# A change to a kernel

A Trainium2 kernel in raw Bass. Each change is traced through the code before it is run; then its result is given, and at the end why.

## The inputs

The reference program's inputs, by name, type and shape:

~~~text
x: float32 [8, 256, 256]
ctx_1024: float32 [8, 77, 256]
mask_BxSxS2_ik0: int32 [8, 256, 77]
mask_Bx1xSxS2_ff0: float32 [8, 1, 256, 77]
L0_attn_Wq: float32 [256, 1024]
L0_attn_Wk: float32 [256, 1024]
L0_attn_Wv: float32 [256, 1024]
L0_attn_Wo: float32 [1024, 256]
L0_xattn_Wq: float32 [256, 256]
L0_xattn_bq: float32 [256]
L0_xattn_Wk: float32 [256, 256]
L0_xattn_bk: float32 [256]
L0_xattn_Wv: float32 [256, 256]
L0_xattn_bv: float32 [256]
L0_xattn_Wo: float32 [256, 256]
L0_xattn_bo: float32 [256]
L0_ffn_router_w: float32 [8, 256]
L0_ffn_W1: float32 [8, 256, 1024]
L0_ffn_b1: float32 [8, 1024]
L0_ffn_W2: float32 [8, 1024, 256]
L0_ffn_b2: float32 [8, 256]
L1_attn_W_in: float32 [1024, 256]
L1_attn_conv_w: float32 [512, 1, 4]
L1_attn_conv_b: float32 [512]
L1_attn_W_g: float32 [1024, 512]
L1_attn_b_g: float32 [1024]
L1_attn_forget_base: float32 [512]
L1_attn_W_out: float32 [256, 512]
L1_xattn_w_q: float32 [256, 256]
L1_xattn_b_q: float32 [256]
L1_xattn_w_k: float32 [256, 256]
L1_xattn_b_k: float32 [256]
L1_xattn_w_v: float32 [256, 256]
L1_xattn_b_v: float32 [256]
L1_xattn_w_o: float32 [256, 256]
L1_xattn_b_o: float32 [256]
L1_ffn_w1: float32 [1024, 256]
L1_ffn_b1: float32 [1024]
L1_ffn_w2: float32 [256, 1024]
L1_ffn_b2: float32 [256]
~~~

## The kernel

This version passes the check below. Parts that the changes do not touch are left out, as marked.

~~~python
from contextlib import ExitStack
import numpy as np
import concourse.bass as bass
from concourse import mybir
F32 = mybir.dt.float32
F16 = mybir.dt.float16
BF16 = mybir.dt.bfloat16
I32 = mybir.dt.int32
ALU = mybir.AluOpType
ACT = mybir.ActivationFunctionType
AX = mybir.AxisListType
P = 128
BATCH, SEQ, DIM = 8, 256, 256
# ... lines 14 to 21 left out
class Ring:
    def __init__(self, steps, first, last, ahead):
        self.steps, self.first, self.last, self.ahead = steps, first, last, ahead
# ... lines 25 to 51 left out
        if first(b) and kind in self.ahead:
# ... lines 53 to 60 left out
    def wait_read(self, engine, free, steps, b):
# ... lines 62 to 65 left out
        for bank, uses in last.items():
            engine.wait_ge(free[bank], uses + 1)
# ... lines 68 to 74 left out
class Norm:
    def __init__(self, ctx, nc, tag, half):
        def sb(name, shape):
            return ctx.enter_context(nc.sbuf_tensor(f"{tag}_{name}", shape, F32))
        def sem(name):
            return ctx.enter_context(nc.semaphore(f"{tag}_{name}"))
# ... lines 81 to 101 left out
    def apply(self, dve, b, t, out):
        dve.wait_ge(self.rstd_ready, b * TPB + t + 1)
        dve.tensor_scalar(out, self.res[:, t], self.mv[:, t, 0:1], self.rstd[:, t],
                          ALU.subtract, ALU.mult).then_inc(self.ln_done, 1)
def first(b):
    return isinstance(b, int) and b == 0
# ... lines 108 to 111 left out
PSCALE = 4096.0
# ... lines 113 to 133 left out
def window_attention(nc, x_dram, xt_dram, wqkv_dram, wo_dram, rope_dram, ident, half, X, next_loads):
    with ExitStack() as ctx:
        def sb(name, shape, dt=F32):
            return ctx.enter_context(nc.sbuf_tensor("wa_" + name, shape, dt))
        def sem(name):
            sems.append(nc.alloc_semaphore("wa_" + name))
            return sems[-1]
        sems = []
        wh = sb("wh", [P, KT_, QKV], F16)
        wl = sb("wl", [P, KT_, QKV], F16)
        wo = sb("wo", [P, HEADS * HD // P, DIM])
        woh = sb("woh", [P, HEADS * HD // P, DIM], F16)
        wol = sb("wol", [P, HEADS * HD // P, DIM], F16)
# ... lines 147 to 149 left out
        xh = sb("xh", [P, 2, KT_, SEQ], F16)
        xl = sb("xl", [P, 2, KT_, SEQ], F16)
# ... lines 152 to 154 left out
        vh = [sb(f"vh{k}", [P, TPB, HEADS, HD + 1], F16) for k in range(2)]
        vl = [sb(f"vl{k}", [P, TPB, HEADS, HD + 1], F16) for k in range(2)]
        probs = [sb(f"probs{k}", [P, 2, SEQ]) for k in range(4)]
        minus_top = sb("minus_top", [P, 2, GH, 2])
        pth = [sb(f"pth{k}", [P, 2 * SEQ], F16) for k in range(4)]
        ptl = [sb(f"ptl{k}", [P, 2 * SEQ], F16) for k in range(4)]
        inv = sb("inv", [P, 2, TPB, 2])
        heads_out = sb("heads_out", [P, TPB, HEADS, HD])
        ht_high = [sb(f"ht_high{k}", [P, HEADS // 2, SEQ], F16) for k in range(2)]
        ht_low = [sb(f"ht_low{k}", [P, HEADS // 2, SEQ], F16) for k in range(2)]
# ... lines 165 to 167 left out
        t_bank = [ctx.enter_context(nc.psum_tensor(f"wa_turned{k}", [P, 512], F32)) for k in range(2)]
# ... lines 169 to 195 left out
        probs_high = sem("probs_high")
        probs_low = sem("probs_low")
# ... lines 198 to 234 left out
        def _(pool):
            identity(pool, ident, consts, 1).then_inc(consts, 1)
# ... lines 237 to 273 left out
        def _(act):
            def split_w(c):
                act.wait_ge(w_loaded[c], 16)
                act.activation(wh[:, :, c * 512:(c + 1) * 512], w_stage(c), ACT.Copy, scale=SCALE).then_inc(w_high, 1)
            def split_x(b, par):
                act.wait_ge(x_loaded[par], 8 * (b - par) + 16)
                act.activation(xh[:, par], x_stage[:, par], ACT.Copy, scale=SCALE).then_inc(x_high, 1)
            def exponential(b, g, i):
# ... lines 282 to 286 left out
                for t in range(TPB):
                    ins = act.activation(probs[2 * (u % 2) + t][:, h, t * WINDOW:t * WINDOW + SPAN],
# ... lines 289 to 291 left out
            def probs_to_high(b, u):
                for h in range(2):
# ... lines 294 to 297 left out
                    act.activation(spans(pth[k][:]), spans(t_bank[h][:]), ACT.Copy, scale=PSCALE).then_inc(probs_high, 1)
            def value(b, par, i, n):
                t, c = divmod(i, 2)
                act.wait_ge(misc_full, n + 1)
                act.activation(vh[par][:, t, 8 * c:8 * c + 8, 0:HD], m_bank[:].rearrange("p (h d) -> p h d", h=8),
                               ACT.Copy, scale=1.0 / SCALE).then_inc(v_high, 1)
            def heads(b, par, i, n):
                act.wait_ge(misc_full, n + 1)
                act.activation(ht_high[par][:, 2 * i:2 * i + 2], m_bank[:].rearrange("p (h q) -> p h q", h=2),
                               ACT.Copy, scale=SCALE).then_inc(heads_high, 1)
            def batch(b, par, before=True, after=True, splits=True):
                for g in range(GROUPS):
# ... lines 310 to 322 left out
                    if first(b) and g == 0:
                        act.wait_ge(wo_loaded, 16)
                        act.activation(woh[:], wo[:], ACT.Copy, scale=SCALE).then_inc(wo_high, 1)
# ... lines 326 to 344 left out
        def _(dve):
            def split_w(c):
                cols = slice(c * 512, (c + 1) * 512)
                dve.wait_ge(w_high, c + 1)
                dve.scalar_tensor_tensor(out=wl[:, :, cols], in0=w_stage(c), scalar=SCALE,
                                         in1=wh[:, :, cols], op0=ALU.mult, op1=ALU.subtract).then_inc(w_low, 1)
            def split_x(b, par):
                dve.wait_ge(x_high, b + 1)
                dve.scalar_tensor_tensor(out=xl[:, par], in0=x_stage[:, par], scalar=SCALE,
                                         in1=xh[:, par], op0=ALU.mult, op1=ALU.subtract).then_inc(x_low, 1)
# ... lines 355 to 367 left out
            def value_low(b, par, i, n):
                t, c = divmod(i, 2)
                dve.wait_ge(v_high, b * 4 + i + 1)
                dve.scalar_tensor_tensor(out=vl[par][:, t, 8 * c:8 * c + 8, 0:HD],
                                         in0=m_bank[:].rearrange("p (h d) -> p h d", h=8), scalar=1.0 / SCALE,
                                         in1=vh[par][:, t, 8 * c:8 * c + 8, 0:HD], op0=ALU.mult,
                                         op1=ALU.subtract).then_inc(misc_free, 1)
# ... lines 375 to 382 left out
            def heads_low(b, par, i):
                dve.wait_ge(heads_high, b * 4 + i + 1)
                dve.scalar_tensor_tensor(out=ht_low[par][:, 2 * i:2 * i + 2], in0=m_bank[:].rearrange("p (h q) -> p h q", h=2),
                                         scalar=SCALE, in1=ht_high[par][:, 2 * i:2 * i + 2], op0=ALU.mult,
                                         op1=ALU.subtract).then_inc(misc_free, 1)
# ... lines 388 to 401 left out
            def probs_rest(b, u):
                for h in range(2):
                    k = 2 * (u % 2) + h
                    dve.wait_ge(probs_high, b * 16 + 2 * u + h + 1)
                    dve.scalar_tensor_tensor(out=spans(ptl[k][:]), in0=spans(t_bank[h][:]), scalar=PSCALE,
                                             in1=spans(pth[k][:]), op0=ALU.mult, op1=ALU.subtract).then_inc(probs_low, 1)
            def batch(b, par, before=True, after=True, splits=True):
                for g in range(GROUPS):
# ... lines 410 to 420 left out
                    probs_rest(b, 2 * g)
# ... lines 422 to 426 left out
                    probs_rest(b, 2 * g + 1)
# ... lines 428 to 435 left out
                    if first(b) and g == 0:
                        dve.wait_ge(wo_high, 1)
                        dve.scalar_tensor_tensor(out=wol[:], in0=wo[:], scalar=SCALE, in1=woh[:], op0=ALU.mult,
                                                 op1=ALU.subtract).then_inc(wo_low, 1)
# ... lines 440 to 444 left out
            for k in range(4):
                dve.memset(probs[k][:], 0.0)
                dve.memset(pth[k][:], 0.0)
                ins = dve.memset(ptl[k][:], 0.0)
# ... lines 449 to 479 left out
        def _(pe):
# ... lines 481 to 519 left out
            def heads(b, i, n):
                misc(n)
                pe.wait_ge(normed, b * 8 + 2 * i + 2)
                for j in range(2):
                    for t in range(TPB):
                        pair = 2 * i + j
                        ins = pe.transpose(m_bank[:, (2 * j + t) * P:(2 * j + t + 1) * P],
                                           heads_out[:, t, 2 * pair:2 * pair + 2].rearrange("p h d -> p (h d)"), ident[:])
# ... lines 528 to 538 left out
            def score(b, par, g):
# ... lines 540 to 547 left out
                for i in range(GH):
                    pe.matmul(s_bank[i][:, 0:2 * SPAN], ident_bf[:], band[:].rearrange("p t s -> p (t s)"),
                              start=True, stop=False, skip_group_check=True)
                for part in range(2):
                    for t in range(TPB):
                        for i in range(GH):
                            rows = slice(FREQS * i, FREQS * (i + 1))
                            ins = pe.matmul(s_bank[i][:, t * SPAN:(t + 1) * SPAN], q[rows, g, part, t * P:(t + 1) * P],
                                            k[rows, g, part, t * WINDOW:t * WINDOW + SPAN], start=False,
                                            stop=(part == 1 and t == TPB - 1), skip_group_check=True)
                ins.then_inc(scores, 1)
            def turn_probs(b, u):
                for h in range(2):
                    pe.wait_ge(exped, GH * (GROUPS * b + u // 2) + 2 * (u % 2) + h + 1)
                    if not (first(b) and u == 0):
                        pe.wait_ge(probs_low, b * 16 + 2 * u + h - 1)
                    for j in range(2):
                        for t in range(TPB):
                            ins = pe.transpose(t_bank[h][:, j * SEQ + t * P:j * SEQ + (t + 1) * P],
                                               probs[2 * (u % 2) + t][:, h, j * P:(j + 1) * P], ident[:])
                    ins.then_inc(probs_t, 1)
            def weigh(b, u, par):
                pe.wait_ge(probs_low, b * 16 + 2 * u + 2)
# ... lines 571 to 574 left out
                for t in range(TPB):
                    for h in range(2):
                        k = 2 * (u % 2) + h
                        n = 0
                        for j in range(2):
                            q = slice(j * SEQ + t * P, j * SEQ + (t + 1) * P)
                            for a, v in ((pth[k], vh[par]), (pth[k], vl[par]), (ptl[k], vh[par])):
# ... lines 582 to 631 left out
CTX = 77
CH, CD = 16, 16
UH = 4
HALF = UH * CD
UNITS = TPB * CH // UH
PAIRS = UNITS // 2
# ... lines 638 to 650 left out
    first=[("key", 0), ("value", 0), ("tokens", 0), ("query", 0)],
# ... lines 652 to 654 left out
class CrossWeights:
    def __init__(self, ctx, nc, tag, additive):
        self.tag, self.additive = tag, additive
        def sb(name, shape, dt=F32):
            return ctx.enter_context(nc.sbuf_tensor(f"{tag}_{name}", shape, dt))
# ... lines 660 to 662 left out
        self.mask = sb("mask", [P, TILES, CTX], F32 if additive else I32)
# ... lines 664 to 667 left out
def cross_attention(nc, weights, ctx_dram, ident, half, X, next_loads=None, table=None):
    tag, additive = weights.tag, weights.additive
    w, bias, rows, mask = weights.w, weights.bias, weights.rows, weights.mask
    with ExitStack() as ctx:
        def sb(name, shape, dt=F32):
            return ctx.enter_context(nc.sbuf_tensor(f"{tag}_{name}", shape, dt))
        def sem(name):
            sems.append(nc.alloc_semaphore(f"{tag}_{name}"))
            return sems[-1]
        sems = []
        context = [sb(f"context{k}", [P, KT_, CTX]) for k in range(2)]
# ... lines 679 to 684 stand in the diff
        km = [sb(f"km{k}", [P, KT_, CH // KT_, CTX]) for k in range(2)]
        v = sb("v", [P, CH, CD])
        vh = [sb(f"vh{k}", [P, CH, CD + 1], F16) for k in range(2)]
        vl = [sb(f"vl{k}", [P, CH, CD + 1], F16) for k in range(2)]
        z = [sb(f"z{k}", [P, 2 * UH, CTX]) for k in range(2)]
        top = sb("top", [P, 2, 2 * UH])
        probs = [sb(f"probs{k}", [P, UH, CTX]) for k in range(2)]
        pth = [sb(f"pth{k}", [P, UH * P], F16) for k in range(2)]
        ptl = [sb(f"ptl{k}", [P, UH * P], F16) for k in range(2)]
        inv = sb("inv", [P, TPB, CH])
        o = sb("o", [P, TPB, CH, CD])
# ... lines 696 to 699 left out
        t_bank = [ctx.enter_context(nc.psum_tensor(f"{tag}_turned{k}", [P, 512], F32)) for k in range(2)]
# ... lines 701 to 706 left out
        ones = sem("ones")
        full = [sem("full0"), sem("full1")]
        free = [sem("free0"), sem("free1")]
        key_masked = sem("key_masked")
        v_high = sem("v_high")
        v_low = sem("v_low")
        token_sum = sem("token_sum")
        scores = sem("scores")
        masked = sem("masked")
        maxed = sem("maxed")
        shift = sem("shift")
# ... lines 718 to 727 stand in the diff
            bank, uses = CA.place(kind, i, b)
            engine.wait_ge(full[bank], uses + 1)
        def both(batch):
            def run(engine):
                batch(0, 0, before=False)
                with engine.Fori(0, BATCH // 2 - 1) as i:
                    batch(2 * i + 1, 1)
                    batch(2 * i + 2, 0)
                batch(BATCH - 1, 1, after=False)
            return run
        block_scope = ExitStack()
        block = block_scope.enter_context(nc.Block())
        @block.sync
        def _(sp):
            def load_context(b, par):
                sp.dma_start(context[par][:], ctx_dram[:, :, bass.ds(b * CTX, CTX)]).then_inc(context_loaded[par], 16)
# ... lines 744 to 764 left out
        def _(pool):
# ... lines 766 to 776 left out
            def mask_keys(b, par, g):
                wait_read(pool, [("key", 0)], b)
                pool.tensor_tensor(km[par][:, g], kb[:, g].unsqueeze(1).broadcast_to((P, CH // KT_, CTX)),
                                   head_of[:].unsqueeze(2).broadcast_to((P, CH // KT_, CTX)), ALU.mult).then_inc(key_masked, 1)
            def subtract(b, c):
                pool.wait_ge(maxed, b * PAIRS + c // 2 + 1)
                k = c // 2 % 2
                heads = slice(UH * (c % 2), UH * (c % 2 + 1))
                pool.tensor_tensor(z[k][:, heads], z[k][:, heads], top[:, k, heads].unsqueeze(2).broadcast_to((P, UH, CTX)),
                                   ALU.subtract).then_inc(shift, 1)
# ... lines 787 to 791 left out
            def batch(b, par, before=True, after=True):
                for c in range(UNITS):
                    if c < UNITS - 2:
                        subtract(b, c + 2)
                    elif after:
                        subtract(b + 1, c + 2 - UNITS)
# ... lines 798 to 807 left out
            subtract(0, 0)
            subtract(0, 1)
# ... lines 810 to 812 left out
        def _(act):
            act.wait_ge(weights.loaded, 64)
            def step(b, par, kind, i, bank, uses):
# ... lines 816 to 819 left out
                if kind == "tokens":
                    ins = act.activation(xt[par][:], src[:].rearrange("p (g q) -> p g q", g=KT_), ACT.Copy)
# ... lines 822 to 824 left out
                elif kind == "key":
                    if not first(b):
                        act.wait_ge(key_masked, b * KT_)
                    for g in range(KT_):
                        ins = act.activation(kb[:, g], src[:, g * CTX:(g + 1) * CTX], ACT.Identity, bias=bias[:, 1, g:g + 1])
                elif kind == "heads":
                    ins = act.activation(ot[:, i], src[:, 0:DIM].rearrange("p (g q) -> p g q", g=KT_), ACT.Copy)
                ins.then_inc(free[bank], 1)
            def value_high(b, par):
                wait_read(act, [("value", 0)], b)
                act.activation(vh[par][0:CTX, :, 0:CD], v[0:CTX], ACT.Copy, scale=SCALE).then_inc(v_high, 1)
            def power(b, c):
                k = c % 2
                act.wait_ge(shift, b * UNITS + c + 1)
                if not (first(b) and c < 2):
                    act.wait_ge(probs_t, b * UNITS + c - 1)
                act.activation(probs[k][:], z[c // 2 % 2][:, UH * k:UH * (k + 1)], ACT.Exp, scale=1.0 if additive else CD ** -0.5).then_inc(exped, 1)
            def batch(b, par, before=True, after=True):
                for c in range(UNITS):
                    k = c % 2
                    act.wait_ge(probs_t, b * UNITS + c + 1)
                    if not (first(b) and c < 2):
                        act.wait_ge(weighted, b * UNITS + c - 1)
                    act.activation(pth[k][0:CTX], t_bank[k][0:CTX], ACT.Copy, scale=PSCALE).then_inc(probs_high, 1)
                    if c < UNITS - 1:
                        power(b, c + 1)
                    elif after:
                        power(b + 1, 0)
# ... lines 853 to 858 stand in the diff
            for kind, i, bank, uses in CA.prologue():
                step(0, 0, kind, i, bank, uses)
            value_high(0, 0)
            power(0, 0)
            both(batch)(act)
            for kind, i, bank, uses in CA.epilogue():
# ... lines 865 to 870 stand in the diff
            ins.then_inc(ones, 1)
            dve.wait_ge(weights.loaded, 64)
            def value(b, par, bank, uses):
                dve.wait_ge(full[bank], uses + 1)
                if not first(b):
                    dve.wait_ge(v_low, b)
                dve.tensor_tensor(v[0:CTX], shared[bank][0:CTX, 0:DIM].rearrange("p (h d) -> p h d", h=CH),
                                  rows[0:CTX, 0].rearrange("p (h d) -> p h d", h=CH), ALU.add).then_inc(free[bank], 1)
            def value_low(b, par):
                dve.wait_ge(v_high, b + 1)
                dve.scalar_tensor_tensor(out=vl[par][0:CTX, :, 0:CD], in0=v[0:CTX], scalar=SCALE,
                                         in1=vh[par][0:CTX, :, 0:CD], op0=ALU.mult, op1=ALU.subtract).then_inc(v_low, 1)
            def mask_scores(b, c):
                k = c // 2 % 2
                dve.wait_ge(scores, b * PAIRS + c // 2 + 1)
                if not (first(b) and c < 4):
                    dve.wait_ge(exped, b * UNITS + c - 2)
                s = s_banks[:, :, 0:CTX]
                m = at(mask if additive else limit, b * TPB + c // (UNITS // TPB)).unsqueeze(1).broadcast_to((P, 2 * UH, CTX))
                if additive:
                    ins = dve.scalar_tensor_tensor(out=z[k][:], in0=s, scalar=CD ** -0.5, in1=m, op0=ALU.mult, op1=ALU.add)
                else:
                    ins = dve.tensor_tensor(z[k][:], s, m, ALU.min)
                ins.then_inc(masked, 1)
            def take_maximum(b, c):
                k = c // 2 % 2
# ... lines 897 to 906 stand in the diff
                dve.reciprocal(inv[:, t], o_bank[t][:, :, CD:CD + 1].squeeze(2)).then_inc(inverted, 1)
                dve.wait_ge(inverted, b * TPB + t + 1)
                if not first(b):
                    wait_read(dve, [("heads", t)], b - 1)
                dve.tensor_tensor(o[:, t], o_bank[t][:, :, 0:CD], inv[:, t].unsqueeze(2).broadcast_to((P, CH, CD)),
                                  ALU.mult).then_inc(normed, 1)
            def residual(b, t, bank, uses):
                dve.wait_ge(full[bank], uses + 1)
                dve.wait_ge(token_sum, b * TPB + t + 1)
                dve.tensor_tensor(norm.res[:, t], shared[bank][:, 0:DIM], xb[:, t], ALU.add).then_inc(free[bank], 1)
                dve.wait_ge(free[bank], uses + 1)
                norm.statistics(dve, b, t)
            def batch(b, par, before=True, after=True):
                for c in range(UNITS):
                    two_on = (b, c + 2) if c < UNITS - 2 else (b + 1, c + 2 - UNITS) if after else None
                    if two_on and c % 2 == 0:
                        mask_scores(*two_on)
                        take_maximum(*two_on)
                    if c == 5:
                        normalise(b, 0)
# ... lines 927 to 933 stand in the diff
                        if kind == "mix":
                            residual(b + CA.serves(kind, i), i, bank, uses)
                    if c == 5 and before:
                        norm.apply(dve, b - 1, 1, at(X, (b - 1) * TPB + 1))
                    if c == 3 and after:
                        value_low(b + 1, 1 - par)
            for kind, i, bank, uses in CA.prologue():
                if kind == "value":
                    value(0, 0, bank, uses)
            value_low(0, 0)
            if not additive:
# ... lines 945 to 958 left out
        def _(pe):
            def step(b, par, kind, i, bank, uses):
# ... lines 961 to 963 left out
                if kind == "tokens":
                    pe.wait_ge(staged[par], 8 * (b - par) + 16)
                    for g in range(KT_):
                        for t in range(TPB):
                            ins = pe.transpose(dst[:, g * SEQ + t * P:g * SEQ + (t + 1) * P],
                                               xs[par][:, t, g * P:(g + 1) * P], ident[:])
# ... lines 970 to 975 left out
                elif kind == "key":
                    pe.wait_ge(context_loaded[par], 8 * (b - par) + 16)
                    for g in range(KT_):
                        for k in range(KT_):
                            ins = pe.matmul(dst[:, g * CTX:(g + 1) * CTX], w[:, 1, k, g * P:(g + 1) * P],
                                            context[par][:, k], start=(k == 0), stop=(k == KT_ - 1))
                elif kind == "value":
                    for k in range(KT_):
                        ins = pe.matmul(dst[0:CTX, 0:DIM], context[par][:, k], w[:, 2, k],
                                        start=(k == 0), stop=(k == KT_ - 1))
                elif kind == "heads":
                    pe.wait_ge(normed, b * TPB + i + 1)
                    for g in range(KT_):
                        ins = pe.transpose(dst[:, g * P:(g + 1) * P],
                                           o[:, i, g * 8:(g + 1) * 8].rearrange("p h d -> p (h d)"), ident[:])
# ... lines 991 to 995 left out
            def score_pair(b, c, par):
                t, part = divmod(c, UNITS // TPB)
                g = part // 2
                if c == 0:
                    wait_read(pe, [("query", 0)], b)
                    pe.wait_ge(key_masked, (b + 1) * KT_)
                if not (first(b) and c == 0):
                    pe.wait_ge(masked, b * PAIRS + c // 2)
                for k in range(2):
                    rows = slice(HALF * k, HALF * (k + 1))
                    ins = pe.matmul(s_banks[:, UH * k:UH * (k + 1), 0:CTX], q[par][rows, g, t * P:(t + 1) * P],
                                    km[par][rows, g, UH * k:UH * (k + 1)], start=True, stop=True)
                ins.then_inc(scores, 1)
            def turn_probs(b, c):
# ... lines 1010 to 1022 stand in the diff
                    pe.wait_ge(normed, b * TPB + t - 1)
                for h in range(UH):
                    head = UH * (c % (UNITS // TPB)) + h
                    cols = slice(h * P, (h + 1) * P)
                    for n, (a, x) in enumerate(((pth[k], vh[par]), (pth[k], vl[par]), (ptl[k], vh[par]))):
                        ins = pe.matmul(o_bank[t][:, head, 0:CD + 1], a[0:CTX, cols], x[0:CTX, head],
                                        start=(n == 0), stop=(n == 2))
                ins.then_inc(weighted, 1)
            def batch(b, par, before=True, after=True):
                for c in range(UNITS):
                    turn_probs(b, c)
                    for kind, i, bank, uses in CA.slot(c, b):
                        d = CA.serves(kind, i)
                        step(b + d, (par + d) % 2, kind, i, bank, uses)
                    if c > 0:
# ... lines 1038 to 1043 stand in the diff
                        score_pair(b + 1, c - 5, 1 - par)
            pe.wait_ge(weights.loaded, 64)
            for kind, i, bank, uses in CA.prologue():
                step(0, 0, kind, i, bank, uses)
            score_pair(0, 0, 0)
            score_pair(0, 2, 0)
            both(batch)(pe)
            weigh(BATCH - 1, UNITS - 1, 1)
            for kind, i, bank, uses in CA.epilogue():
                step(BATCH - 1, 1, kind, i, bank, uses)
        block_scope.close()
        nc.clear_and_free_semaphores(sems)
# ... lines 1056 to 1072 left out
HSCALE = 16.0
CHUNKS = 4
class Slots:
# ... lines 1076 to 1088 left out
    def wait_filled(self, engine):
        engine.wait_ge(self.zeroed, 16 * FILLS)
def route(nc, router_dram, slots, ident, X, slot, starts, ahead_of_experts, binary):
    with ExitStack() as ctx:
        binary.hold(ctx, nc)
        def sb(name, shape, dt=F32):
            return ctx.enter_context(nc.sbuf_tensor("rt_" + name, shape, dt))
        def sem(name):
            return ctx.enter_context(nc.semaphore("rt_" + name))
        router = sb("router", [P, KT_, EXPERTS])
        before = sb("before", [P, P])
        after = sb("after", [P, P])
        before_bf = sb("before_bf", [P, P], BF16)
        ones_bf = sb("ones_bf", [P, P], BF16)
        ones = sb("ones", [P, TILES])
# ... lines 1104 to 1108 left out
        router_h = sb("router_h", [P, KT_, EXPERTS], F16)
        router_l = sb("router_l", [P, KT_, EXPERTS], F16)
        xh = [sb(f"xh{k}", [P, KT_, 2 * P], F16) for k in range(2)]
        xl = [sb(f"xl{k}", [P, KT_, 2 * P], F16) for k in range(2)]
# ... lines 1113 to 1192 left out
        def _(pool):
# ... lines 1194 to 1203 left out
            pool.memset(ones[:], 1.0).then_inc(consts, 1)
# ... lines 1205 to 1220 left out
        def _(act):
            act.wait_ge(router_loaded, 16)
            act.activation(router_h[:], router[:], ACT.Copy, scale=SCALE).then_inc(router_high, 1)
            for j in range(TILES // 2):
# ... lines 1225 to 1227 left out
                act.activation(xh[j % 2][:], x_bank[j % 2][:], ACT.Copy, scale=SCALE).then_inc(x_high, 1)
            act.wait_ge(gap_ready, 1)
            act.activation(power[:], gap[:], ACT.Exp, scale=UNSCALE).then_inc(power_ready, 1)
            for n in range(4):
                act.wait_ge(keys_turned, n + 1)
                act.activation(keys[:, n * 512:(n + 1) * 512], k_bank[:, n * 512:(n + 1) * 512], ACT.Copy).then_inc(keys_ready, 1)
# ... lines 1234 to 1249 left out
        def _(dve):
# ... lines 1251 to 1259 left out
            dve.scalar_tensor_tensor(out=router_l[:], in0=router[:], scalar=SCALE, in1=router_h[:],
                                     op0=ALU.mult, op1=ALU.subtract).then_inc(router_low, 1)
            for j in range(TILES // 2):
                dve.wait_ge(x_high, j + 1)
                dve.scalar_tensor_tensor(out=xl[j % 2][:], in0=x_bank[j % 2][:], scalar=SCALE, in1=xh[j % 2][:],
                                         op0=ALU.mult, op1=ALU.subtract).then_inc(x_low, 1)
# ... lines 1266 to 1269 left out
            dve.tensor_tensor(gap[:], l, wide(best[:]), ALU.subtract).then_inc(gap_ready, 1)
# ... lines 1271 to 1283 left out
            then(dve.tensor_tensor(offset_bf[:, SIGNED], offset_bf[:, SIGNED], half_bf[:, SIGNED], ALU.subtract))
# ... lines 1285 to 1301 left out
            then(dve.tensor_tensor(own_gap[:], keys[:].rearrange("p (t q) -> p t q", q=P),
                                   key[:].unsqueeze(2).broadcast_to((P, TILES, P)), ALU.subtract))
# ... lines 1304 to 1323 left out
            then(dve.tensor_tensor_scan(upto[:], ones[:], total, 0.0, ALU.mult, ALU.add))
            then(dve.tensor_tensor(place[:], r_bank[:, 48:50].rearrange("p a e -> p (a e)"), upto[:], ALU.add))
            then(dve.scalar_tensor_tensor(out=place[:], in0=place[:], scalar=float(BASE), in1=total, op0=ALU.add, op1=ALU.subtract))
# ... lines 1327 to 1334 left out
        def _(pe):
            for j in range(TILES // 2):
                if j >= 2:
                    pe.wait_ge(x_low, j - 1)
                for t in range(2):
                    for g in range(KT_):
                        ins = pe.transpose(x_bank[j % 2][:, g, t * P:(t + 1) * P], X[:, 2 * j + t, g * P:(g + 1) * P], ident[:])
# ... lines 1342 to 1346 left out
            for j in range(TILES):
                ins = pe.transpose(k_bank[:, j * P:(j + 1) * P], key[:, j:j + 1].broadcast_to((P, P)), ident[:])
# ... lines 1349 to 1352 left out
            pe.matmul(r_bank[:, 0:TILES].rearrange("p t e -> p (t e)"), ones_bf[:], offset_bf[:].rearrange("p t e -> p (t e)"),
                      start=True, stop=False, skip_group_check=True)
            def row(j, table, share):
                for i in range(TILES):
                    if i != j:
                        ins = pe.matmul(r_bank[:, i], table[:, i * P:(i + 1) * P], share[:, j],
                                        start=False, stop=False, skip_group_check=True)
# ... lines 1360 to 1370 left out
            for j in range(TILES):
                for n, table in enumerate((own_before, own_after)):
                    ins = pe.matmul(r_bank[:, j], table[:, j], onehot_bf[:, j], start=False,
                                    stop=(j == TILES - 1 and n == 1), skip_group_check=True)
# ... lines 1375 to 1379 left out
def experts(nc, router_dram, w1_dram, w2_dram, bias_dram, slots, slot, ident, X, next_loads, gates, binary):
    with ExitStack() as ctx:
        def sb(name, shape, dt=F32):
            return ctx.enter_context(nc.sbuf_tensor("ex_" + name, shape, dt))
        def sem(name):
            return ctx.enter_context(nc.semaphore("ex_" + name))
# ... lines 1386 to 1388 left out
        w1h = [sb(f"w1h{k}", [P, KT_, FF], F16) for k in range(2)]
        w1l = [sb(f"w1l{k}", [P, KT_, FF], F16) for k in range(2)]
        w2h = [sb(f"w2h{k}", [P, FT, DIM], F16) for k in range(2)]
        w2l = [sb(f"w2l{k}", [P, FT, DIM], F16) for k in range(2)]
# ... lines 1393 to 1406 left out
        def wait_weights(engine, n, k):
            engine.wait_ge(w_loaded[k], 16 * (n - k) + 32)
# ... lines 1409 to 1412 left out
        def split1(dve, n, k, c):
            dve.tensor_scalar(w1h[k][:, :, cols(c)], stage1[k][:, :, cols(c)], SCALE, None, ALU.mult).then_inc(w1_high, 1)
            dve.wait_ge(w1_high, n * CHUNKS + c + 1)
            dve.scalar_tensor_tensor(out=w1l[k][:, :, cols(c)], in0=stage1[k][:, :, cols(c)], scalar=SCALE, in1=w1h[k][:, :, cols(c)],
                                     op0=ALU.mult, op1=ALU.subtract).then_inc(w1_low, 1)
        def high2(act, n, k, c):
            act.activation(w2h[k][:, tiles(c)], stage2[k][:, tiles(c)], ACT.Copy, scale=SCALE).then_inc(w2_high, 1)
        def take_bias(act, n, k):
            act.activation(bias[k][:], at(biases, n), ACT.Copy)
            act.activation(bias_h[k][:], at(biases, n)[:, 0:FT], ACT.Copy, scale=HSCALE).then_inc(bias_ready, 1)
        def low2(dve, n, k, c):
            dve.wait_ge(w2_high, n * CHUNKS + c + 1)
            dve.scalar_tensor_tensor(out=w2l[k][:, tiles(c)], in0=stage2[k][:, tiles(c)], scalar=SCALE, in1=w2h[k][:, tiles(c)],
                                     op0=ALU.mult, op1=ALU.subtract).then_inc(w2_low, 1)
# ... lines 1427 to 1448 left out
        route(nc, router_dram, slots, ident, X, slot, starts,
              {"sync": first_loads, "vector": first_split, "scalar": first_high2}, binary)
        xe = sb("xe", [ROWS, RT, DIM])
        xh = sb("xh", [P, KT_, UNIT], F16)
        xl = sb("xl", [P, KT_, UNIT], F16)
        h = [sb(f"h{m}", [P, UNIT]) for m in range(FT)]
        hh = [sb(f"hh{m}", [P, UNIT], F16) for m in range(FT)]
        hl = [sb(f"hl{m}", [P, UNIT], F16) for m in range(FT)]
# ... lines 1457 to 1477 left out
        def all_units(engine, unit):
            unit(0, 0, 0)
            with engine.Fori(0, SIDE // 2) as i:
                unit(2 * i + 1, 1, 2 * i + 1)
                unit(2 * i + 2, 0, 2 * i + 2)
            end = engine.value_load(starts[0:1, 0:1], min_val=SIDE + 1, max_val=END)
            with engine.Fori(SIDE, end) as u:
# ... lines 1485 to 1525 left out
        def _(act):
            def split_x(u):
                act.wait_ge(x_turned, u + 1)
                act.activation(xh[:], x_turn, ACT.Copy, scale=SCALE).then_inc(x_high, 1)
            def unit(u, k, n, prepare=True):
# ... lines 1531 to 1535 left out
                for m in range(FT):
                    act.wait_ge(up, u * FT + m + 1)
                    act.activation(hh[m][:], u_bank[m % 4][:, 0:UNIT], ACT.Relu, scale=UNSCALE * HSCALE, bias=bias_h[k][:, m:m + 1])
                    act.activation(h[m][:], u_bank[m % 4][:, 0:UNIT], ACT.Relu, scale=UNSCALE, bias=bias[k][:, m:m + 1]).then_inc(h_ready, 1)
# ... lines 1540 to 1542 left out
                for g in range(KT_):
                    act.wait_ge(down, u * KT_ + g + 1)
                    act.activation(yt[:, g], d_bank[g][:, 0:UNIT], ACT.Identity, scale=1.0 / (SCALE * HSCALE),
# ... lines 1546 to 1550 left out
        def _(dve):
            def split_x(u):
                dve.wait_ge(x_high, u + 1)
                dve.scalar_tensor_tensor(out=xl[:], in0=x_turn, scalar=SCALE, in1=xh[:],
                                         op0=ALU.mult, op1=ALU.subtract).then_inc(x_low, 1)
# ... lines 1556 to 1559 left out
            def unit(u, k, n, prepare=True):
                for m in range(FT):
                    dve.wait_ge(h_ready, u * FT + m + 1)
                    dve.scalar_tensor_tensor(out=hl[m][:], in0=h[m][:], scalar=HSCALE, in1=hh[m][:],
                                             op0=ALU.mult, op1=ALU.subtract).then_inc(h_low, 1)
# ... lines 1565 to 1578 left out
        def _(pe):
            def turn_x(u):
# ... lines 1581 to 1583 left out
                for g in range(KT_):
                    for t in range(RT):
                        ins = pe.transpose(turned[:, g, t * ROWS:(t + 1) * ROWS], xe[:, t, g * P:(g + 1) * P], ident[0:ROWS, 0:ROWS])
                ins.then_inc(x_turned, 1)
            def turn_y(u):
                pe.wait_ge(yt_ready, u * KT_ + 2)
                pe.wait_ge(x_low, u + 2)
                for t in range(RT):
                    for g in range(KT_):
                        ins = pe.transpose(turned[0:ROWS, t // 2, (t % 2) * DIM + g * P:(t % 2) * DIM + (g + 1) * P],
                                           yt[:, g, t * ROWS:(t + 1) * ROWS], ident[:])
# ... lines 1595 to 1636 left out
class Gates:
    def __init__(self, ctx, nc):
        def sb(name, shape):
            return ctx.enter_context(nc.sbuf_tensor("re_" + name, shape, F32))
        def sem(name):
            return ctx.enter_context(nc.semaphore("re_" + name))
# ... lines 1643 to 1687 left out
def recurrence(nc, gates, slots, slot, ident, half, X, next_loads):
    with ExitStack() as ctx:
        def sb(name, shape, dt=F32):
            return ctx.enter_context(nc.sbuf_tensor("re_" + name, shape, dt))
        def sem(name):
            return ctx.enter_context(nc.semaphore("re_" + name))
        w_gh = sb("w_gh", [P, HT, 2 * HID], F16)
        w_gl = sb("w_gl", [P, HT, 2 * HID], F16)
# ... lines 1696 to 1705 left out
        convh = [sb(f"convh{k}", [P, HT, SEQ], F16) for k in range(2)]
        convl = [sb(f"convl{k}", [P, HT, SEQ], F16) for k in range(2)]
# ... lines 1708 to 1754 left out
        def both(batch):
            def run(engine):
                batch(0, 0, before=False)
                with engine.Fori(0, BATCH // 2 - 2) as i:
# ... lines 1759 to 1820 left out
        def _(act):
            act.wait_ge(consts, 1)
            for j in range(HT):
                act.activation(w_gh[:, j], w_g[:, j], ACT.Copy, scale=SCALE).then_inc(g_high, 1)
            def tokens(b):
                act.wait_ge(x_turned, b + 1)
                act.activation(xt[:], x_bank[:], ACT.Copy).then_inc(x_ready, 1)
            def conv_input(b):
                if not first(b):
                    act.wait_ge(conved, b * TAPS * HT)
                for p in range(2):
                    act.wait_ge(in_done, 4 * b + p + 1)
                    act.activation(padded[:, 2 * p:2 * p + 2, TAPS - 1:], i_bank[p][:], ACT.Copy).then_inc(in_read, 1)
            def high(b, par, p):
                act.wait_ge(conved, b * TAPS * HT + TAPS * 2 * (p + 1))
                act.activation(convh[par][:, 2 * p:2 * p + 2], conv[par][:, 2 * p:2 * p + 2], ACT.Copy,
                               scale=HSCALE).then_inc(conv_high, 1)
            def keep(b, p):
                act.wait_ge(chain, 4 * b + 2 * p + 1)
                act.activation(alpha[p][:], d[p][:], ACT.Copy, scale=-1.0, bias=1.0).then_inc(alpha_ready, 1)
# ... lines 1841 to 1846 left out
            def tile(b, m):
# ... lines 1848 to 1851 left out
                act.activation(tf[:, k], g_bank[m][:, 0], ACT.Tanh, scale=GSCALE, bias=half_bias[:, 0, m:m + 1]).then_inc(tf_done, 1)
                if not first(b):
                    act.wait_ge(scaled_ready, 2 * b + p - 1)
                act.activation(ti[p][:, k], g_bank[m][:, 1], ACT.Tanh, scale=GSCALE, bias=half_bias[:, 1, m:m + 1]).then_inc(ti_done, 1)
# ... lines 1856 to 1858 left out
                act.activation(T[p][:, k], tf[:, k], ACT.Tanh, scale=rate[:, m:m + 1], bias=rate[:, m:m + 1])
                act.activation(E[p][:, k], tf[:, k], ACT.Exp, scale=minus_twice[:, m:m + 1],
                               bias=minus_twice[:, m:m + 1]).then_inc(T_done, 1)
            def root(b, p):
                act.wait_ge(chain, 4 * b + 2 * p + 2)
                act.activation(beta[p][:], nb[p][:], ACT.Sqrt, scale=-0.25, bias=tiny[:]).then_inc(beta_ready, 1)
# ... lines 1865 to 1894 left out
        def _(dve):
# ... lines 1896 to 1933 left out
            def low(b, par, p):
                dve.wait_ge(conv_high, 2 * b + p + 1)
                dve.scalar_tensor_tensor(out=convl[par][:, 2 * p:2 * p + 2], in0=conv[par][:, 2 * p:2 * p + 2], scalar=HSCALE,
                                         in1=convh[par][:, 2 * p:2 * p + 2], op0=ALU.mult, op1=ALU.subtract).then_inc(conv_low, 1)
# ... lines 1938 to 1981 left out
            for j in range(HT):
                dve.wait_ge(g_high, j + 1)
                dve.scalar_tensor_tensor(out=w_gl[:, j], in0=w_g[:, j], scalar=SCALE, in1=w_gh[:, j],
                                         op0=ALU.mult, op1=ALU.subtract).then_inc(g_low, 1)
# ... lines 1986 to 1996 left out
        def _(pe):
            pe.wait_ge(gates.w_loaded, 48)
            def turn(b, par):
# ... lines 2000 to 2002 left out
                for g in range(KT_):
                    for t in range(TPB):
                        ins = pe.transpose(x_bank[:, g, t * P:(t + 1) * P], xs[par][:, t, g * P:(g + 1) * P], ident[:])
# ... lines 2006 to 2054 left out
class BinaryWeights:
    def __init__(self, ctx, nc):
        def sb(name, shape, dt=F32):
            return ctx.enter_context(nc.sbuf_tensor("bf_" + name, shape, dt))
        self.sign1 = sb("sign1", [P, KT_, FF], F16)
        self.sign2 = sb("sign2", [P, FT, DIM], F16)
# ... lines 2061 to 2064 left out
        def sem(name):
            return ctx.enter_context(nc.semaphore("bf_" + name))
# ... lines 2067 to 2072 left out
    def hold(self, ctx, nc):
        self.w1 = ctx.enter_context(nc.sbuf_tensor("bf_w1", [P, KT_, FF], F32))
        self.w2 = ctx.enter_context(nc.sbuf_tensor("bf_w2", [P, FT, DIM], F32))
        self.ones = ctx.enter_context(nc.sbuf_tensor("bf_ones", [P, P], F32))
    def make_ones(self, pool):
        pool.memset(self.ones[:], 1.0).then_inc(self.ones_ready, 1)
# ... lines 2079 to 2084 left out
    def add_sizes(self, pe, bank):
        pe.wait_ge(self.ones_ready, 1)
        pe.wait_ge(self.sized, 1)
        for m in range(FT):
            for g in range(KT_):
                ins = pe.matmul(bank[:, m:m + 1], self.w1[:, g, m * P:(m + 1) * P], self.ones[:, 0:1],
# ... lines 2091 to 2093 left out
        for m in range(FT):
            ins = pe.matmul(bank[:, 512:512 + DIM], self.ones[:], self.w2[:, m], start=(m == 0), stop=(m == FT - 1))
# ... lines 2096 to 2104 left out
def binary_ffn(nc, weights, ident, half, X, out):
    with ExitStack() as ctx:
        def sb(name, shape, dt=F32):
            return ctx.enter_context(nc.sbuf_tensor("bf_" + name, shape, dt))
        def sem(name):
            return ctx.enter_context(nc.semaphore("bf_" + name))
# ... lines 2111 to 2114 left out
        xh = [sb(f"xh{k}", [P, KT_, SEQ], F16) for k in range(2)]
        xl = [sb(f"xl{k}", [P, KT_, SEQ], F16) for k in range(2)]
        h = sb("h", [P, FT, SEQ])
        hh = [sb(f"hh{k}", [P, FT, SEQ], F16) for k in range(2)]
        hl = [sb(f"hl{k}", [P, FT, SEQ], F16) for k in range(2)]
# ... lines 2120 to 2138 left out
        def all_batches(batch):
            def run(engine):
                batch(0, 0)
                batch(1, 1)
                with engine.Fori(1, BATCH // 2 - 1) as i:
# ... lines 2144 to 2191 left out
        def _(act):
            def tokens(b, par):
# ... lines 2194 to 2196 left out
                act.activation(xh[par][:], x_bank[:], ACT.Copy, scale=SCALE).then_inc(x_high, 1)
            def hidden(b, s):
# ... lines 2199 to 2201 left out
                for k in range(2):
                    m = 2 * s + k
                    ins = act.activation(h[:, m], u_bank[s][:, k], ACT.Gelu, scale=alpha1[:, m:m + 1], bias=b1[:, m:m + 1])
                ins.then_inc(h_ready, 1)
            def high(b, par, s):
# ... lines 2207 to 2209 left out
                act.activation(hh[par][:, 2 * s:2 * s + 2], h[:, 2 * s:2 * s + 2], ACT.Copy, scale=HSCALE).then_inc(h_high, 1)
# ... lines 2211 to 2226 left out
        def _(dve):
            def tokens_low(b, par):
                dve.wait_ge(x_high, b + 1)
                dve.scalar_tensor_tensor(out=xl[par][:], in0=x_bank[:], scalar=SCALE, in1=xh[par][:],
                                         op0=ALU.mult, op1=ALU.subtract).then_inc(x_low, 1)
            def low(b, par, s):
                dve.wait_ge(h_high, 4 * b + s + 1)
                t = slice(2 * s, 2 * s + 2)
                dve.scalar_tensor_tensor(out=hl[par][:, t], in0=h[:, t], scalar=HSCALE, in1=hh[par][:, t],
                                         op0=ALU.mult, op1=ALU.subtract).then_inc(h_low, 1)
# ... lines 2237 to 2269 left out
        def _(pe):
            def turn(b, par):
# ... lines 2272 to 2274 left out
                for g in range(KT_):
                    for t in range(TPB):
                        ins = pe.transpose(x_bank[:, g, t * P:(t + 1) * P], xs[par][:, t, g * P:(g + 1) * P], ident[:])
# ... lines 2278 to 2314 left out
def build(nc, ins, out):
    with ExitStack() as ctx:
        X = ctx.enter_context(nc.sbuf_tensor("tokens", [P, TILES, DIM], F32))
        ident = ctx.enter_context(nc.sbuf_tensor("ident", [P, P], F32))
# ... lines 2319 to 2322 left out
        with ExitStack() as only:
            cross0 = CrossWeights(only, nc, "ca0", additive=False)
            window_attention(nc, ins["x"], ins["xt"], ins["wqkv"], ins["wo0"], ins["rope"], ident, half, X,
                             loads(cross0, "xw0", "xb0", "xr0", "mask0"))
            slots.hold(only, nc)
            cross_attention(nc, cross0, ins["context"], ident, half, X, table=slots)
# ... lines 2329 to 2335 left out
        experts(nc, ins["router"], ins["ew1"], ins["ew2"], ins["eb"], slots, slot, ident, X, ahead_loads, gates, binary)
        cross1 = CrossWeights(ctx, nc, "ca1", additive=True)
        recurrence(nc, gates, slots, slot, ident, half, X, loads(cross1, "xw1", "xb1", "xr1", "mask1"))
        cross_attention(nc, cross1, ins["context"], ident, half, X)
        binary_ffn(nc, binary, ident, half, X, out)
def kernel(**inputs):
# ... lines 2342 to 2360 left out
    arrays = {
# ... lines 2362 to 2366 left out
        "context": halves(a["ctx_1024"].reshape(BATCH * CTX, DIM).T),
        "mask0": np.ascontiguousarray(a["mask_BxSxS2_ik0"].reshape(TILES, P, CTX).transpose(1, 0, 2)),
        "mask1": np.ascontiguousarray(a["mask_Bx1xSxS2_ff0"].reshape(TILES, P, CTX).transpose(1, 0, 2)),
# ... lines 2370 to 2393 left out
    ins = {k: nc.dram_tensor("in_" + k, v.shape, mybir.dt.from_np(v.dtype), kind="ExternalInput").ap()
           for k, v in arrays.items()}
# ... lines 2396 to 2399 left out
~~~

## The check

Each version is built for the chip and then run in the instruction-level simulator with its race detector on. The run must end, and the outputs must be finite and agree with the reference within bounds. A version can fail by a data race, a semaphore race, a deadlock, NaN or inf, wrong values, a read of memory that it has not written, or a refusal by the build. The simulator fills memory that was never written with NaN and refuses most reads of bytes that still belong to an earlier tile.

## Change 1, to the kernel above

~~~diff
--- before.py
+++ after.py
@@ -679,6 +679,7 @@
         xs = [sb(f"xs{k}", [P, TPB, DIM]) for k in range(2)]
         limit = None if additive else sb("limit", [P, TILES, CTX])
         head_of = sb("head_of", [P, CH // KT_])
+        minus = sb("minus", [P, P], F16)
         xt = [sb(f"xt{k}", [P, KT_, SEQ]) for k in range(2)]
         q = [sb(f"q{k}", [P, KT_, SEQ]) for k in range(2)]
         kb = sb("kb", [P, KT_, CTX])
@@ -718,10 +719,14 @@
         exped = sem("exped")
         probs_t = sem("probs_t")
         probs_high = sem("probs_high")
-        probs_low = sem("probs_low")
+        even_low = sem("even_low")
+        rest_left = sem("rest_left")
+        odd_low = sem("odd_low")
         weighted = sem("weighted")
         inverted = sem("inverted")
         normed = sem("normed")
+        def wait_low(engine, b, c):
+            engine.wait_ge(odd_low if c % 2 else even_low, b * PAIRS + c // 2 + 1)
         def wait_read(engine, steps, b):
             CA.wait_read(engine, free, steps, b)
         def wait_full(engine, kind, i, b):
@@ -853,6 +858,9 @@
                     for kind, i, bank, uses in CA.slot(c, b):
                         d = CA.serves(kind, i)
                         step(b + d, (par + d) % 2, kind, i, bank, uses)
+                    if c % 2:
+                        act.wait_ge(rest_left, b * PAIRS + c // 2 + 1)
+                        act.activation(ptl[1][0:CTX], t_bank[1][0:CTX], ACT.Copy, scale=PSCALE).then_inc(odd_low, 1)
                     if c == 2 and after:
                         value_high(b + 1, 1 - par)
             act.wait_ge(ones, 1)
@@ -865,6 +873,7 @@
                 step(BATCH - 1, 1, kind, i, bank, uses)
         @block.vector
         def _(dve):
+            dve.tensor_scalar(minus[:], ident[:], -1.0 / PSCALE, None, ALU.mult)
             for k in range(2):
                 dve.memset(vh[k][:, :, CD:CD + 1], SCALE)
                 ins = dve.memset(vl[k][:, :, CD:CD + 1], 0.0)
@@ -897,10 +906,9 @@
                 dve.wait_ge(masked, b * PAIRS + c // 2 + 1)
                 dve.tensor_reduce(top[:, k], z[k][:], AX.X, ALU.max).then_inc(maxed, 1)
             def probs_rest(b, c):
-                k = c % 2
                 dve.wait_ge(probs_high, b * UNITS + c + 1)
-                dve.scalar_tensor_tensor(out=ptl[k][0:CTX], in0=t_bank[k][0:CTX], scalar=PSCALE, in1=pth[k][0:CTX],
-                                         op0=ALU.mult, op1=ALU.subtract).then_inc(probs_low, 1)
+                dve.scalar_tensor_tensor(out=ptl[0][0:CTX], in0=t_bank[0][0:CTX], scalar=PSCALE, in1=pth[0][0:CTX],
+                                         op0=ALU.mult, op1=ALU.subtract).then_inc(even_low, 1)
             def normalise(b, t):
                 dve.wait_ge(weighted, b * UNITS + (t + 1) * (UNITS // TPB))
                 dve.wait_ge(normed, b * TPB + t)
@@ -927,7 +935,8 @@
                     if c == 1 and before:
                         normalise(b - 1, 1)
                         norm.apply(dve, b - 1, 0, at(X, (b - 1) * TPB))
-                    probs_rest(b, c)
+                    if c % 2 == 0:
+                        probs_rest(b, c)
                     for kind, i, bank, uses in CA.slot(c, b):
                         if kind == "value":
                             value(b + 1, 1 - par, bank, uses)
@@ -1010,13 +1019,20 @@
                 k = c % 2
                 pe.wait_ge(exped, b * UNITS + c + 1)
                 if not (first(b) and c < 2):
-                    pe.wait_ge(probs_low, b * UNITS + c - 1)
+                    wait_low(pe, b, c - 2)
                 for h in range(UH):
-                    ins = pe.transpose(t_bank[k][0:CTX, h * P:(h + 1) * P], probs[k][:, h], ident[:])
+                    ins = pe.matmul(t_bank[k][0:CTX, h * P:(h + 1) * P], probs[k][:, h], ident[:], start=(h == 0),
+                                    stop=(k == 0), is_transpose=True, skip_group_check=True)
                 ins.then_inc(probs_t, 1)
+            def take_high(b, c):
+                pe.wait_ge(probs_high, b * UNITS + c + 1)
+                if first(b) and c == 1:
+                    pe.wait_ge(ones, 1)
+                pe.matmul(t_bank[1][0:CTX], minus[0:CTX, 0:CTX], pth[1][0:CTX], start=False, stop=True,
+                          skip_group_check=True).then_inc(rest_left, 1)
             def weigh(b, c, par):
                 k, t = c % 2, c // (UNITS // TPB)
-                pe.wait_ge(probs_low, b * UNITS + c + 1)
+                wait_low(pe, b, c)
                 if c == 0:
                     pe.wait_ge(v_low, b + 1)
                 if c % (UNITS // TPB) == 0 and not first(b):
@@ -1038,6 +1054,8 @@
                         weigh(b, c - 1, par)
                     elif before:
                         weigh(b - 1, UNITS - 1, 1 - par)
+                    if c % 2:
+                        take_high(b, c)
                     if c in (1, 3):
                         score_pair(b, c + 3, par)
                     if c in (5, 7) and after:
~~~

### Trace

1. Hunks in order.
   - Hunk 1: new SBUF tensor `minus` [128,128] F16, 256 bytes per partition.
   - Hunk 2: `probs_low` becomes `even_low` and `odd_low`, `rest_left` is new, and so is the helper `wait_low`.
   - Hunk 3: ACT writes `ptl[1][0:CTX]` from `t_bank[1]` on odd units, after `rest_left`, and increments `odd_low`.
   - Hunk 4: DVE writes `minus` from `ident`.
   - Hunk 5: `probs_rest` serves slot 0 only and increments `even_low`.
   - Hunk 6: `probs_rest` is called on even c only.
   - Hunk 7: `turn_probs` uses `matmul(..., is_transpose=True)` with `start=(h == 0)`; `take_high` adds minus·pth[1] into `t_bank[1]`; `turn_probs` and `weigh` use `wait_low`.
   - Hunk 8: PE calls `take_high(b, c)` on odd c, after the weigh.

2. Constants. TPB is 2, CH 16 and UH 4, so UNITS = 8 and PAIRS = 4; CTX = 77. `t_bank[k]` is [128,512] F32, exactly one 2 KiB bank. `pth[k]` is [128,512] F16.

3. Semaphore values of `wait_low`. `even_low` gets one increment per even unit, four per batch, all from DVE. `odd_low` gets four per batch, all from ACT.
   - b=0, c=2: `wait_low(pe, 0, 0)` waits even_low >= 1, given by `probs_rest(0,0)`.
   - b=0, c=3: odd_low >= 1, given by the rest of unit 1.
   - b=1, c=0: c-2 = -2, -2 % 2 = 0 and -2//2+1 = 0, so even_low >= 4, all of batch 0.
   - b=1, c=1: -1 % 2 = 1 and -1//2+1 = 0, so odd_low >= 4.
   - Final `weigh(7, 7, 1)`: odd_low >= 28+3+1 = 32. ACT makes 4·8 = 32.
   
   `rest_left` is waited at b·4+c//2+1 and raised once per odd unit by PE alone. Each semaphore has one incrementing engine, so no foreign increment can satisfy a wait.

4. Is the arithmetic right? `minus` is ident·(-1/4096), with diagonal -2^-12, a normal fp16 value. `take_high` gives minus[0:77,0:77].T @ pth[1][0:77] = -pth/4096, shape [77,512], matching `t_bank[1][0:CTX]`. The bank then holds t - pth/4096, and ACT's scale of 4096 leaves 4096t - pth, the old DVE result. A product of an fp16 value and a power of two is exact in fp32, so the small remainder survives. This closes.

5. Do the written-bits let that matmul add? For k=1, h=0 has start=True. The Trainium skill's PSUM page says this clears the whole bank over the quadrants written (77 partitions, three quadrants), then sets its own columns 0..127. h=1..3 have start=False and find clear bits at 128..511, so they overwrite and set. A stale bit would have added the previous remainder, but the h=0 clear covers those columns too. The page also says an fp32 transpose does set the bits, unlike 2-byte ones; `probs`, `ident` and the bank are all F32. `take_high` with start=False therefore finds all 512 columns set and accumulates. For k=0 the same writes end in plain overwritten data.

6. Is `matmul(..., is_transpose=True)` the same operation as `transpose`? The transpose is in.T @ identity, with `probs[k][:, h]` [128,77] as lhsT and `ident` [128,128] as the moving operand; output [77,128] fits. Input and output dtypes agree. The new matmul has both operands F16, contraction 77, 512 columns, one bank. ACT reads the bank with stop=False still pending; a synchronised read mid-group is allowed by the same page, and `skip_group_check=True` is on every matmul of the group. The passing code's `s_bank` and `r_bank` groups carry the same argument.

7. Is `minus` written before PE reads it? DVE writes it first, then the memsets, and `ins.then_inc(ones, 1)` sits on a later DVE instruction. DVE is a strict FIFO, and the DRAIN empties the pipe between instructions, so the later completion implies the earlier. PE waits `ones` >= 1 at `first(b) and c == 1`, the first `take_high`. Later calls follow it on PE. `ident` was already in use in the block before this one, so it is written.

8. Accesses to `t_bank[1]`. The chain is PE transposes, `probs_t`, ACT reads into `pth[1]`, `probs_high`, PE `take_high`, `rest_left`, ACT reads into `ptl[1]`, `odd_low`, next transposes at c+2. Each PE write into the bank waits for ACT's preceding read, and each ACT read waits for a PE completion increment. DVE no longer touches bank 1. For bank 0, DVE reads after `probs_high`, and PE rewrites after `even_low`. No two engines meet in one bank.

9. WAR on `ptl[1]`, now written by ACT. The reader is `weigh(b, c-2)`. Earlier in the same ACT iteration, `act.wait_ge(weighted, b * UNITS + c - 1)` has passed, which means weigh c-2 is finished. At b=1, c=1 the value is 8, all of batch 0. At b=0, c=1 there is no earlier reader. For `pth[1]`, `take_high` is a new reader; ACT waited `rest_left` itself before the next overwrite. Visibility to `weigh(b,c)` of `pth[1]` comes through odd_low, behind the pth write in ACT's FIFO.

10. Can the new ACT–PE handshake deadlock? ACT at odd c: probs_high(c), power(c+1), slot steps, wait rest_left. PE at c: turn_probs(c), slot steps, weigh(c-1), take_high(c).
    - take_high(c) needs probs_high(c), which ACT issues before it waits.
    - ACT slot steps need PE's same slot steps, which precede take_high.
    - weigh(c-1), c-1 even, needs even_low from DVE at c-1. DVE there waits for scores: at c=0 pair 2 from PE c=7 of the batch before (in batch 0 from `score_pair(0, 2, 0)` ahead of the loop), at c=2 pair 4 from PE c=1, at c=4 pair 6 from PE c=3, at c=6 the next batch's pair 0 from PE c=5; all are earlier on PE.
    - turn_probs(c+1) needs exped from power(c+1), ahead of the new ACT wait.
    - At c=7, power(b+1,0) waits for `shift`, fed by pool from DVE's maximum at c=6, which needs the scores of PE c=5. None needs take_high(b,7).
    - PE c=0 of the next batch runs weigh(b,7), needing odd_low of ACT c=7, released by take_high(b,7) in PE c=7.

11. Could score_pair, now behind take_high, close a cycle? score_pair(b,4) at c=1 waits on probs_high(b,1). ACT reaches that after `weighted` >= 8b, from PE c=0. DVE `normalise(b,0)` at c=5 waits weighted 8b+4, from weigh(b,3) at PE c=4; its odd_low comes from ACT c=3 and take_high(b,3). All dependencies go backward. `value_high` at ACT c=2 needs DVE's value step, whose slot is in left-out lines; the new wait adds only a dependency on PE c=1.

12. Ends of the loops. `take_high` and the ACT rest depend only on `c % 2`, not on `before` or `after`, so the counts match in all eight batches. `first(b)` is false for loop expressions, as intended. Both sets of sems come from `sem`, so the final clear covers the new names. The printed lines show no remaining use of `probs_low` in cross attention; the window block has its own.

13. Space grows by 256 bytes per partition; the total cannot be formed. Two extra semaphores per cross block are few.

14. Weighing. The riskiest new access is `take_high` accumulating into `t_bank[1]` over four transposes; `start=(h == 0)` closes the bit state, and `pe.wait_ge(probs_high, b * UNITS + c + 1)` closes the order. No fault was found in data order, counts, bits or values. What remains is how the builder treats a non-start transpose and the unseen space total. The forecast is a pass.

Verdict before the run: it passes the check (chance of passing: 88 in 100).

### Result

The version passed the check. It also gave the right result on a Trainium2 chip.

## Why change 1 passed

A near version produced NaN or inf:

~~~text
NonfiniteError: ca0_inv has 12288 nonfinite elements, 37.5%
~~~

From that version to this one:

~~~diff
--- before.py
+++ after.py
@@ -1022,5 +1022,5 @@
                     wait_low(pe, b, c - 2)
                 for h in range(UH):
-                    ins = pe.matmul(t_bank[k][0:CTX, h * P:(h + 1) * P], probs[k][:, h], ident[:], start=True,
+                    ins = pe.matmul(t_bank[k][0:CTX, h * P:(h + 1) * P], probs[k][:, h], ident[:], start=(h == 0),
                                     stop=(k == 0), is_transpose=True, skip_group_check=True)
                 ins.then_inc(probs_t, 1)
~~~

The easiest place to break is the bank state before `take_high`, whose `start=False` must find set bits in all 512 columns of `t_bank[1]`. The rule comes from the Trainium skill's PSUM page: a start clears the bits of the whole bank in the quadrants written, and a matmul without start adds only where the bit is set. With `start=(h == 0)` only the first transpose clears. The next three find clear bits, overwrite and set them. The subtraction then adds everywhere, and ACT writes `4096t - pth` to `ptl[1]`.

In the near version `start=True` cleared the bank at each head, so only columns 384 to 511 kept set bits. `take_high` overwrote columns 0 to 383 with `-pth/4096`, and ACT turned that into `-pth`. The `SCALE` column then summed `pth` and `-pth`, likely to exactly zero, and `dve.reciprocal` gave inf in `ca0_inv`.

The message fits: odd units are half of all units and three of their four heads are lost, so 3/8 = 37.5%. `inv` has 128·2·16 = 4096 elements, so 12288 is 3/8 of eight times that. The order holds through `probs_high`, `rest_left` and `odd_low`.

The trace in hindsight. The forecast was right. Step 5 decided it: the one clear at h=0, bits set by the fp32 transposes, then an add over 512 columns. Step 7's reason is loose in one part: "the DRAIN empties the pipe between instructions". The Trainium skill's VectorE page calls that DRAIN a start-to-start gap and not a data-visibility fence. What carries the step is the strict FIFO: the increment of `ones`, which PE waits for, sits on a DVE instruction later than the write of `minus`, and the later completion implies the earlier. The recounted waits of steps 3, 9, 10 and 11 stand. The pass settles step 14's two doubts, the builder's treatment of a transpose without start and the space. Step 11 rested partly on left-out slot lines for the value step, and the run ended without a deadlock.

To carry over. When a change adds a non-start matmul onto a PSUM bank filled by several fp32 transposes in the same quadrants, check that only the first of them has start set, since each start clears the bits of the whole bank in the quadrants written.
